# A change to a kernel

A Trainium2 kernel in raw Bass. Each change is traced through the code before it is run; then its result is given, and at the end why.

## The inputs

From the reference program:

~~~python
kernel_name = 'mk_lm_tower_d1_tok_ids512_r4_189e75'
~~~

The reference program's inputs, by name, type and shape:

~~~text
x: int32 [128, 128]
L0_tok_weight: float32 [12500, 128]
L0_tok_num_value: int32 [12500]
L0_tok_is_num: bool [12500]
L0_attn_Wq: float32 [128, 512]
L0_attn_Wkv: float32 [128, 1024]
L0_attn_scale: float32 [8]
L0_attn_mix_pre: float32 [8, 8]
L0_attn_mix_post: float32 [8, 8]
L0_attn_Wout: float32 [512, 128]
L0_attn_bout: float32 [128]
L0_ffn_Wr_sp: float32 [128, 8]
L0_ffn_br_sp: float32 [8]
L0_ffn_Wr_fq: float32 [128, 8]
L0_ffn_br_fq: float32 [8]
L0_ffn_Ws1: float32 [128, 512]
L0_ffn_bs1: float32 [512]
L0_ffn_Ws2: float32 [512, 128]
L0_ffn_bs2: float32 [128]
L0_ffn_W1_sp: float32 [8, 128, 512]
L0_ffn_b1_sp: float32 [8, 512]
L0_ffn_W2_sp: float32 [8, 512, 128]
L0_ffn_b2_sp: float32 [8, 128]
L0_ffn_W1_fq: float32 [8, 128, 512]
L0_ffn_b1_fq: float32 [8, 512]
L0_ffn_W2_fq: float32 [8, 512, 128]
L0_ffn_b2_fq: float32 [8, 128]
~~~

## The kernel

This version passes the check below. Parts that the changes do not touch are left out, as marked.

~~~python
# ... lines 1 to 4 stand in the diff
F32R = mybir.dt.float32r
BF16 = mybir.dt.bfloat16
I32 = mybir.dt.int32
U8 = mybir.dt.uint8
ALU = mybir.AluOpType
ACT = mybir.ActivationFunctionType
X_AXIS = mybir.AxisListType.X
P = 128
VOCAB, D = 12500, 128
B, N = 128, 128
TILES = B * N // P
H, DH = 8, 64
HD = H * DH
HC = HD // P
E, FF = 8, 512
FC = FF // P
CAP = 1280
ROWS = E * CAP
BANKS = 2
RE = BANKS * E
EPS = 1e-5
MASK_VAL = -1e-9
TWO_PI_HI = 6.28125
TWO_PI_LO = 0.0019353071795864769
INV_TWO_PI = 0.15915494309189535
# ... lines 30 to 35 stand in the diff
VR = VOCAB // VP
VC = 10
def need(eng, sem, count, most=None):
    if isinstance(count, int):
        if most is not None:
            count = min(count, most)
        if count <= 0:
            return
    eng.wait_ge(sem, count)
def need_apart(eng, sem, count):
    need(eng, sem, count)
    if not isinstance(count, int):
        eng.nop(nofuse=True)
class Chain:
    def __init__(self, eng, sem):
        self.eng, self.sem, self.n, self.at = eng, sem, 0, None
    def inc(self, ins):
        self.n += 1
        ins.then_inc(self.sem, 1)
    def wait(self, apart=False):
        if self.at is None:
            self.eng.wait_ge(self.sem, self.n)
        else:
            i, first, per, before = self.at
            self.eng.wait_ge(self.sem, i * per + (self.n - first * per))
            if apart:
                self.eng.nop(nofuse=True)
# ... lines 63 to 68 left out
        _, _, per, before = self.at
# ... lines 70 to 72 left out
def pipelined(eng, step, body, first, last, lead, end, chain=None, per=0):
# ... lines 74 to 84 left out
def build(nc, x, weight, num_value, is_num, Wq, Wkv, scale, mix_pre, mix_post, Wout, bout,
          Wr_sp, br_sp, Wr_fq, br_fq, Ws1, bs1, Ws2, bs2,
          W1_sp, b1_sp, W2_sp, b2_sp, W1_fq, b1_fq, W2_fq, b2_fq, out):
    table = nc.dram_tensor("table", (VOCAB, D), F32).ap()
    sent = [nc.dram_tensor(f"sent_{b}", (ROWS, D), F32).ap() for b in ("sp", "fq")]
    answered = [nc.dram_tensor(f"answered_{b}", (ROWS, D), F32).ap() for b in ("sp", "fq")]
    with ExitStack() as whole:
        def keep(name, shape, dt=F32):
            return whole.enter_context(nc.sbuf_tensor(name, shape, dt))
        ident = keep("ident", [P, P])
        h_sb = keep("h_sb", [P, TILES * D])
        ids = keep("ids", [P, B], I32)
        slots = keep("slots", [P, TILES * BANKS], I32)
        gates = keep("gates", [P, TILES * BANKS])
# ... lines 99 to 121 stand in the diff
    with ExitStack() as s:
        def sb(name, shape, dt=F32):
            return s.enter_context(nc.sbuf_tensor(name, shape, dt))
        def sem(name):
            return s.enter_context(nc.semaphore(name))
# ... lines 127 to 130 left out
        part = sb("part", [VP, 4, VR])
# ... lines 132 to 156 left out
        s_num, s_small, s_zero, s_put = sem("s_num"), sem("s_small"), sem("s_zero"), sem("s_put")
        s_row = [sem(f"s_row{k}") for k in range(2)]
        s_const, s_freq, s_angle, s_reduced, s_clamped = (sem("s_const"), sem("s_freq"), sem("s_angle"), sem("s_reduced"),
                                                          sem("s_clamped"))
# ... lines 161 to 167 stand in the diff
        for b in range(BANKS):
            z_t = sent[b].rearrange("(p n r) d -> n p (r d)", p=P, r=ZR)
            fills += [z_t[n] for n in range(ROWS // P // ZR)]
# ... lines 171 to 174 left out
        def _(sp):
            sp.dma_start(num_i[:, :], num_value.rearrange("(p r) -> p r", p=VP)).then_inc(s_num, 16)
            sp.dma_start(isn[:, :], is_num.rearrange("(p r) -> p r", p=VP)).then_inc(s_num, 16)
            for dst, src in ((idx_i[:, :], x), (wq[:, :], Wq), (wkv[:, :], Wkv),
                             (mix_src[:, HC:2 * HC, :], Wout.rearrange("(c p) n -> p c n", p=P)),
                             (pre[:, :], mix_pre), (postT[:, :], mix_post.rearrange("h g -> g h")),
                             (sc[:, :], scale.rearrange("(h o) -> h o", o=1))):
                sp.dma_start(dst, src, allow_slow_non_contiguous=True).then_inc(s_small, 16)
# ... lines 183 to 191 stand in the diff
            nc.gpsimd.memset(ident[:, :], 0.0).then_inc(s_const, 1)
            nc.gpsimd.memset(off_diag[:, :], 1).then_inc(s_const, 1)
            nc.gpsimd.memset(head_of[:, :], 1.0).then_inc(s_const, 1)
            nc.gpsimd.memset(minus[:, :], MASK_VAL).then_inc(s_const, 1)
            pool.wait_ge(s_const, 4)
            nc.gpsimd.affine_select(out=ident[:, :], in_=ident[:, :], compare_op=ALU.not_equal, fill=1.0,
                                    base=0, pattern=[[-1, P]], channel_multiplier=1).then_inc(s_const, 1)
            nc.gpsimd.affine_select(out=off_diag[:, :], in_=off_diag[:, :], compare_op=ALU.not_equal, fill=0,
                                    base=0, pattern=[[-1, P]], channel_multiplier=1).then_inc(s_const, 1)
            nc.gpsimd.affine_select(out=head_of[:, :], in_=head_of[:, :], compare_op=ALU.is_ge, fill=0.0,
                                    base=0, pattern=[[1, HD]], channel_multiplier=-DH).then_inc(s_const, 1)
            pool.wait_ge(s_const, 7)
            nc.gpsimd.affine_select(out=head_of[:, :], in_=head_of[:, :], compare_op=ALU.is_ge, fill=0.0,
                                    base=DH - 1, pattern=[[-1, HD]], channel_multiplier=DH).then_inc(s_const, 1)
            link = Chain(pool, s_p)
            def make_angle(c):
# ... lines 208 to 215 left out
                nc.gpsimd.tensor_scalar(t, t, 1.0, -ROUND, ALU.mult, ALU.add).then_inc(s_turned, 1)
            pool.wait_ge(s_freq, 3)
            for c in range(CHUNKS):
                need(pool, s_sine, c - 2)
# ... lines 220 to 225 stand in the diff
            act.wait_ge(s_turn, 1)
            link.inc(nc.scalar.activation(mix_src[:, 0:HC, :].rearrange("p c n -> p (c n)"), ps_t[0][:, :], ACT.Copy))
            link.inc(nc.scalar.activation(wkT[:, :, :].rearrange("p c n -> p (c n)"), ps_t[1][:, :], ACT.Copy))
# ... lines 229 to 231 left out
            for c in range(CHUNKS):
                if c < 2 * HC:
                    for g in range(H):
                        ins = nc.scalar.activation(mixed[:, c, g * D:(g + 1) * D], mix_src[:, c, :], ACT.Copy,
                                                   scale=mix_co[:, c, g:g + 1])
                    ins.then_inc(s_mixed, 1)
# ... lines 238 to 240 left out
                if c:
                    act.wait_ge(s_done, c)
                    act.dma_start(t_t[:, chunk(c - 1)], h_sb[0:VP, chunk(c - 1)]).then_inc(s_put, 16)
                if c in (HC + 1, CHUNKS - 1):
                    w = int(c == CHUNKS - 1)
                    act.wait_ge(s_M, w + 1)
                    nc.scalar.activation(mats["MN"[w] + "_hi"][:, :], (ps_m, ps_n)[w][:, :], ACT.Copy).then_inc(s_hi, 1)
            act.wait_ge(s_done, CHUNKS)
            act.dma_start(t_t[:, chunk(CHUNKS - 1)], h_sb[0:VP, chunk(CHUNKS - 1)]).then_inc(s_put, 16)
# ... lines 250 to 275 left out
        def _(dve):
# ... lines 277 to 301 left out
            for c in range(CHUNKS):
                a, t = angle[c % 3][:, :], turns[c % 2][:, :]
                dve.wait_ge(s_turned, c + 1)
                link(nc.vector.scalar_tensor_tensor(a, t, -TWO_PI_HI, a, ALU.mult, ALU.add))
                nc.vector.scalar_tensor_tensor(a, t, -TWO_PI_LO, a, ALU.mult, ALU.add).then_inc(s_reduced, 1)
# ... lines 307 to 310 left out
                if c == 1:
# ... lines 312 to 314 left out
                    for k in range(2):
                        link.inc(nc.vector.tensor_copy(masked[k][:, :].rearrange("p (g j) -> p g j", g=H),
                                                       diag[:, :].unsqueeze(2).to_broadcast([P, H, N])))
            dve.wait_ge(s_hi, 2)
# ... lines 319 to 330 stand in the diff
    LOGIT_COL, CUM_COL = D, D + BATCH * RE
    with ExitStack() as s:
        def sb(name, shape, dt=F32):
            return s.enter_context(nc.sbuf_tensor(name, shape, dt))
        def pb(name, cols):
# ... lines 336 to 341 stand in the diff
        xT_hi = sb("xT_hi", [P, 4, 2 * N], F32R)
        xT_lo = sb("xT_lo", [P, 4, 2 * N], F32R)
        w_hi = [sb(f"w_hi{k}", [P, 2, H, N], F32R) for k in range(2)]
        w_lo = [sb(f"w_lo{k}", [P, 2, H, N], F32R) for k in range(2)]
        nmax = [sb(f"nmax{k}", [P, H]) for k in range(2)]
        expd = [sb(f"expd{k}", [P, H * N]) for k in range(2)]
        total = [sb(f"total{k}", [P, H]) for k in range(4)]
        rtotal = [sb(f"rtotal{k}", [P, H]) for k in range(2)]
# ... lines 350 to 376 stand in the diff
        place = sb("place", [P, BATCH * BANKS])
        slot = sb("slot", [P, BATCH * BANKS])
        over = sb("over", [P, BATCH * BANKS])
        ps_s = pb("ps_s", H * N)
        ps_ut = pb("ps_ut", H * D)
        ps_w = [pb(f"ps_w{k}", 512) for k in range(2)]
        ps_x = pb("ps_x", 512)
        ps_o = pb("ps_o", 512)
# ... lines 385 to 391 stand in the diff
        block = s.enter_context(nc.Block())
        def live(i, k):
            return not isinstance(i, int) or 0 <= BODY * i + k < TILES
        def tile(i, k):
            return i * BODY + k
        def group(i, k):
            return i * (BODY // 2) + k // 2
        def quad(i, k):
            return i * (BODY // 4) + k // 4
        def batch(i, k):
            return i * (BODY // BATCH) + k // BATCH
        def landed(i, k):
# ... lines 404 to 431 stand in the diff
                    need(pool, S["rtot"], tile(i, k - 1))
                    need(pool, S["turned"], tile(i, k - 3))
                    nc.gpsimd.tensor_tensor(prob[k % 2][:, :].rearrange("p (g j) -> p g j", g=H),
# ... lines 435 to 437 left out
                if live(i, k + 10):
# ... lines 439 to 445 left out
                    need_apart(pool, S["resid"], tile(i, k + 3))
                    nc.gpsimd.indirect_dma_start(
                        got[(k + 10) % 8][:, :], None, table,
                        bass.IndirectOffsetOnAxis(ap=gi[((k + 10) // 4) % 2][:, (k + 10) % 4:(k + 10) % 4 + 1], axis=0),
                    ).then_inc(s_got[(k + 10) % 8], 16)
# ... lines 451 to 457 stand in the diff
                    if live(i, k - 8):
                        need(pool, S["stat2"], quad(i, k - 8) + 1)
                    need(pool, S["x_made"], group(i, k), GROUPS)
                    need(pool, S["x2"], group(i, k - 12), GROUPS)
                    if not isinstance(i, int):
                        pool.nop(nofuse=True)
# ... lines 464 to 470 stand in the diff
                        pool.wait_ge(s_zeroed, 16 * (BANKS * ROWS // P // 10))
                    need_apart(pool, S["routed"], batch(i, t) + 1)
                    late = isinstance(i, int) and tile(i, t) >= LATE
                    for b in range(1 if late else BANKS):
                        send(nc, sent, x2, to_row, t, b, s_sent[t // 2 % 8])
            pipelined(pool, step, BODY, FIRST, LAST, LEAD, END, link, PCHAIN)
            for k in range(8):
# ... lines 478 to 484 stand in the diff
                    need(pe, S["x2T"], quad(i, k - 12) + 1)
# ... lines 486 to 500 stand in the diff
                    m, b = k // 2, k % 2
                    need(pe, S["copied"], tile(i, k))
                    need(pe, S["w_lo"], group(i, k) * 4 + 4)
                    cols = slice(b * N, (b + 1) * N)
                    hi, lo = xT_hi[:, m % 4, cols], xT_lo[:, m % 4, cols]
                    for n, (lhs, rhs) in enumerate(((hi, w_hi), (hi, w_lo), (lo, w_hi))):
                        r = rhs[m % 2][:, b, :, :].rearrange("p g j -> p (g j)")
                        for half in range(2):
                            mm = nc.tensor.matmul(ps_s[:, half * 512:(half + 1) * 512], lhs,
                                                  r[:, half * 512:(half + 1) * 512], start=(n == 0), stop=(n == 2))
                    mm.then_inc(S["scored"], 1)
                if live(i, k - 3):
                    need(pe, S["normed"], tile(i, k - 2))
                    need(pe, S["u_out"], tile(i, k - 3))
                    for g in range(H):
                        mm = nc.tensor.transpose(ps_ut[:, g * N:(g + 1) * N], prob[(k - 3) % 2][:, g * N:(g + 1) * N], ident[:, :])
                    mm.then_inc(S["turned"], 1)
# ... lines 518 to 567 left out
        def _(act):
            def step(i, k):
# ... lines 570 to 591 left out
                    need(act, S["turned"], tile(i, k - 2))
                    need(act, S["pv"], tile(i, k - 4))
                    nc.scalar.activation(probT[(k - 3) % 2][:, :], ps_ut[:, :], ACT.Copy).then_inc(S["turn_out"], 1)
                if live(i, 2 * (k // 2 + 1)):
                    m = k // 2 + 1
                    for q in (2 * (k % 2), 2 * (k % 2) + 1):
                        need(act, S["w_made"], group(i, 2 * m) * 4 + q + 1)
                        need(act, S["scored"], tile(i, 2 * m) - 2)
                        nc.scalar.activation(w_hi[m % 2][:, :, 2 * q:2 * q + 2, :].rearrange("p b g j -> p g b j"),
                                             ps_w[q % 2][:, :].rearrange("p (g b j) -> p g b j", g=2, b=2),
                                             ACT.Copy).then_inc(S["w_hi"], 1)
                if k % 2 and live(i, k + 3):
# ... lines 604 to 606 left out
                    nc.scalar.activation(xT_hi[:, ((k + 3) // 2) % 4, :], ps_x[:, 0:2 * N], ACT.Copy).then_inc(S["xhi"], 1)
                if live(i, k - 1):
                    exps(range(3, 8)).then_inc(S["expd"], 1)
                if k % BATCH == 1 and live(i, k - 17):
                    need(act, S["gate_in"], batch(i, k - 17) + 1)
                    nc.scalar.activation(expo[:, :], work[:, :], ACT.Exp).then_inc(S["gate_exp"], 1)
            pipelined(act, step, BODY, FIRST, LAST, LEAD, END)
# ... lines 614 to 621 stand in the diff
                return t[:, :].unsqueeze(2).to_broadcast([P, BATCH * BANKS, E])
            def step(i, k):
# ... lines 624 to 628 left out
                if j == 0 and live(i, k - 12):
                    c = (k - 12) % BATCH * RE
# ... lines 631 to 637 stand in the diff
                                            ps_o[:, CUM_COL:CUM_COL + (BATCH + 1) * RE].rearrange("p (t e) -> p t e", e=RE),
                                            carry[:, :].unsqueeze(1).to_broadcast([P, BATCH + 1, RE]), ALU.add).then_inc(S["cum_out"], 1)
# ... lines 640 to 652 left out
                if live(i, 2 * (k // 2 + 1)):
                    m = k // 2 + 1
                    for q in (2 * (k % 2), 2 * (k % 2) + 1):
                        need(dve, S["w_hi"], group(i, 2 * m) * 4 + q + 1)
                        dst, hi = (w[m % 2][:, :, 2 * q:2 * q + 2, :].rearrange("p b g j -> p g b j") for w in (w_lo, w_hi))
                        nc.vector.tensor_tensor(dst, ps_w[q % 2][:, :].rearrange("p (g b j) -> p g b j", g=2, b=2),
                                                hi.bitcast(F32), ALU.subtract).then_inc(S["w_lo"], 1)
# ... lines 660 to 693 left out
                    need(dve, S["resid"], tile(i, k - 3))
# ... lines 695 to 708 left out
                    nc.vector.tensor_tensor(xT_lo[:, c, :], ps_x[:, 0:2 * N], xT_hi[:, c, :].bitcast(F32), ALU.subtract).then_inc(S["xlo"], 1)
# ... lines 710 to 718 left out
            def router(i, k):
# ... lines 720 to 728 left out
                    nc.vector.tensor_tensor(by_expert(work), by_expert(logits), over_experts(top), ALU.subtract).then_inc(S["gate_in"], 1)
# ... lines 730 to 740 left out
                if at == 2:
# ... lines 742 to 745 left out
                    link.wait()
# ... lines 747 to 751 left out
                if at == 3:
                    link.wait()
# ... lines 754 to 756 left out
                    link.wait()
# ... lines 758 to 761 left out
                    yield
                    link.wait()
# ... lines 764 to 791 stand in the diff
        res = [sb(f"res{k}", [P, 2, D]) for k in range(2)]
        back = [sb(f"back{k}", [P, D]) for k in range(8)] if which else []
        back_i = [sb(f"back_i{k}", [P, 8], I32) for k in range(4)]
        part = [sb(f"part{k}", [P, 2, D]) for k in range(2)]
# ... lines 796 to 807 stand in the diff
        def live(i, k):
            return not isinstance(i, int) or 0 <= BODY * i + k < GROUPS
        def group(i, k):
            return i * BODY + k
        def expert(i, k):
            return i * 2 + k // EACH if routed else 0
        def opens(k):
# ... lines 815 to 820 stand in the diff
        def tile(i, t):
            return i * (BODY * TILES // GROUPS) + t
        def round_of(i, t, ring):
            return i * (BODY * TILES // GROUPS // ring) + t // ring
        def dram_rows(t, i, k):
            return t[bass.ds(group(i, k) * G, G), :].rearrange("(s p) d -> p s d", p=P)
        @block.sync
        def _(sp):
            if which == 0:
# ... lines 830 to 853 stand in the diff
                    sp.dma_start(dst, res[(k - 1) % 2][:, :, :]).then_inc(s_put[(k - 1) % 2], 16)
            pipelined(sp, step, BODY, FIRST, LAST, 4, GROUPS + 2)
            for k in range(2):
                sp.wait_ge(s_put[k], 16 * GROUPS // 2)
        @block.tensor
        def _(pe):
            def step(i, k):
# ... lines 861 to 880 stand in the diff
                    mm.then_inc(S["up"], 1)
                if live(i, k - 1):
                    c, w = (k - 1) % 2, side(k - 1)
                    need(pe, S["gelu"], group(i, k))
                    need(pe, S["out"], group(i, k) - 2)
# ... lines 886 to 892 stand in the diff
        def _(act):
            def step(i, k):
                if live(i, k + 1):
# ... lines 896 to 898 left out
                    nc.scalar.activation(xT_hi[c][:, :], ps_x[c][:, 0:G], ACT.Copy).then_inc(S["xhi"], 1)
                if live(i, k):
                    c = k % 2
# ... lines 902 to 922 stand in the diff
                        t = tile(i, 2 * (k + 2) + b)
                        ins = nc.vector.tensor_scalar(rows[k % 2][:, b, :], h_sb[:, bass.ds(t * D, D)],
                                                      norm2[:, bass.ds(t * 2, 1)], norm2[:, bass.ds(t * 2 + 1, 1)],
                                                      ALU.subtract, ALU.mult)
                    ins.then_inc(S["rows"], 1)
                if live(i, k + 1):
                    c = (k + 1) % 2
                    need(dve, S["xhi"], group(i, k) + 2)
                    nc.vector.tensor_tensor(xT_lo[c][:, :], ps_x[c][:, 0:G], xT_hi[c][:, :].bitcast(F32), ALU.subtract).then_inc(S["xlo"], 1)
                if which == 1 and live(i, k - 1):
                    for t in gathered(k - 1):
# ... lines 934 to 936 left out
                        nc.vector.scalar_tensor_tensor(a, back[t % 8][:, :], gates[:, bass.ds(n * 2, 1)], a,
                                                       ALU.mult, ALU.add).then_inc(S["added"], 1)
                if live(i, k - 1):
                    c = (k - 1) % 2
                    if which == 2:
                        need(dve, S["out"], group(i, k) - 2)
                        for b in range(2):
# ... lines 944 to 946 left out
                            ins = nc.vector.scalar_tensor_tensor(part[c][:, b, :], back[t % 8][:, :], gates[:, bass.ds(n * 2 + 1, 1)],
                                                                 acc[:, bass.ds(n * D, D)], ALU.mult, ALU.add)
                        ins.then_inc(S["part"], 1)
                    need(dve, S["down"], group(i, k))
                    need(dve, s_put[c], (i * (BODY // 2) + (k - 1) // 2) * 16)
                    if which == 2:
# ... lines 953 to 959 stand in the diff
        @block.gpsimd
        def _(pool):
            if which == 0:
                pool.wait_ge(S["index"], 16)
                per = TILES // 16
                with pool.Fori(0, 16) as i:
                    at = bass.ds(i * (per * D), per * D)
                    nc.gpsimd.tensor_tensor(acc[:, at].rearrange("p (t d) -> p t d", t=per),
                                            h_sb[:, at].rearrange("p (t d) -> p t d", t=per),
                                            part[0][:, 0, :].unsqueeze(1).to_broadcast([P, per, D]), ALU.add).then_inc(S["added"], 1)
# ... lines 970 to 972 left out
                pool.wait_ge(S["late"], 16 * (TILES - LATE))
                return
            bank = which - 1
# ... lines 976 to 1014 left out
~~~

## The check

Each version is built for the chip and then run in the instruction-level simulator with its race detector on. The run must end, and the outputs must be finite and agree with the reference within bounds. A version can fail by a data race, a semaphore race, a deadlock, NaN or inf, wrong values, a read of memory that it has not written, or a refusal by the build. The simulator fills memory that was never written with NaN and refuses most reads of bytes that still belong to an earlier tile.

## Change 1, to the kernel above

~~~diff
--- before.py
+++ after.py
@@ -1,4 +1,5 @@
 from contextlib import ExitStack
+from types import SimpleNamespace
 import concourse.bass as bass
 from concourse import mybir
 F32 = mybir.dt.float32
@@ -30,6 +31,9 @@
 ROUND = 12582912.0
 PI_BELOW = 3.1415925
 DROPPED = 1 << 20
+GROUP = 2 * P
+EACH = CAP // GROUP
+RING = EACH
 BATCH = 8
 LATE = TILES - 2 * BATCH
 VP = 125
@@ -99,23 +103,59 @@
         x2 = [keep(f"x2_{k}", [P, D]) for k in range(16)]
         to_row = [keep(f"to_row{k}", [P, BATCH * BANKS], I32) for k in range(2)]
         norm2 = keep("norm2", [P, TILES * 2])
+        banks = ((W1_sp, b1_sp, W2_sp, b2_sp), (W1_fq, b1_fq, W2_fq, b2_fq), (Ws1, bs1, Ws2, bs2))
+        first = expert_slot(keep, 0)
+        first.loaded, first.s_hi, first.s_lo = (whole.enter_context(nc.semaphore(n)) for n in ("w_loaded", "w_hi", "w_lo"))
         with ExitStack() as s:
             zeros = s.enter_context(nc.sbuf_tensor("zeros", [P, 10 * D], F32))
             s_zeroed = s.enter_context(nc.semaphore("s_zeroed"))
+            C = router_constants(lambda n, shape, dt=F32: s.enter_context(nc.sbuf_tensor(n, shape, dt)))
             mats = {n: s.enter_context(nc.sbuf_tensor(n, [P, H * D], F32R))
                     for n in ("M_hi", "M_lo", "N_hi", "N_lo")}
             masked = [s.enter_context(nc.sbuf_tensor(f"masked{k}", [P, H * N], F32)) for k in range(2)]
             off_diag = s.enter_context(nc.sbuf_tensor("off_diag", [P, N], I32))
             setup(nc, x, weight, num_value, is_num, Wq, Wkv, scale, mix_pre, mix_post, Wout,
-                  table, sent, ident, ids, mats, masked, off_diag, h_sb, zeros, s_zeroed)
-            attention(nc, bout, Wr_sp, br_sp, Wr_fq, br_fq, table, sent, ident, h_sb, ids, slots,
+                  bout, Wr_sp, br_sp, Wr_fq, br_fq, table, sent, ident, ids, mats, masked, off_diag, h_sb, zeros,
+                  s_zeroed, C)
+            attention(nc, banks[0], first, C, table, sent, ident, h_sb, ids, slots,
                       gates, norm2, x2, to_row, mats, masked, off_diag, s_zeroed)
         acc = keep("acc", [P, TILES * D])
-        for which, weights in enumerate(((W1_sp, b1_sp, W2_sp, b2_sp), (W1_fq, b1_fq, W2_fq, b2_fq), (Ws1, bs1, Ws2, bs2))):
-            feed_forward(nc, which, *weights, bs2, sent, x2, to_row, answered, ident, h_sb, slots, gates, norm2, acc,
-                         out.rearrange("b n d -> (b n) d"))
+        rows = [keep(f"rows{k}", [P, 2, D]) for k in range(RING)]
+        s_in = [whole.enter_context(nc.semaphore(f"in{k}")) for k in range(RING)]
+        for which in range(3):
+            feed_forward(nc, which, banks, first, bs2, sent, x2, to_row, answered, ident, h_sb, slots, gates, norm2, acc,
+                         rows, s_in, out.rearrange("b n d -> (b n) d"))
+def router_constants(sb):
+    return SimpleNamespace(
+        power=sb("power", [P, 8]), wr=sb("wr", [P, RE]), br_b=sb("br_b", [P, RE]), bout_b=sb("bout_b", [P, D]),
+        tri=sb("tri", [P, P], BF16),
+        ones=sb("ones", [P, P], BF16),
+        rank=sb("rank", [P, E]), rank_i=sb("rank_i", [P, E], I32),
+        chosen=sb("chosen", [P, (BATCH + 1) * RE], BF16),
+        carry=sb("carry", [P, RE]),
+        mv1=[sb(f"mv1_{k}", [P, 4, 2]) for k in range(2)],
+        mv2=[sb(f"mv2_{k}", [P, 4, 2]) for k in range(2)],
+        var=sb("var", [P, 8]))
+def expert_slot(sb, k):
+    return SimpleNamespace(w1=sb(f"w1_{k}", [P, FF]), w1_hi=sb(f"w1_hi{k}", [P, FF], F32R), w1_lo=sb(f"w1_lo{k}", [P, FF], F32R),
+                           w2=sb(f"w2_{k}", [P, FC, D]), b1_c=sb(f"b1_{k}", [P, FC]), b2_b=sb(f"b2_{k}", [P, D]))
+def load_expert(sp, weights, e, slot, sem):
+    W1, b1, W2, b2 = weights
+    if len(W1.shape) == 3:
+        W1, b1, W2, b2 = (t[bass.ds(e, 1)] for t in weights)
+        src = (W1.rearrange("o d f -> (o d) f"), b1.rearrange("o (c p) -> p (o c)", p=P),
+               W2.rearrange("o (c p) d -> p (o c) d", p=P), b2.to_broadcast([P, D]))
+    else:
+        src = (W1, b1.rearrange("(c p) -> p c", p=P), W2.rearrange("(c p) d -> p c d", p=P),
+               b2.rearrange("(o d) -> o d", o=1).to_broadcast([P, D]))
+    for dst, one in zip((slot.w1[:, :], slot.b1_c[:, :], slot.w2[:, :, :], slot.b2_b[:, :]), src):
+        sp.dma_start(dst, one, allow_slow_non_contiguous=True).then_inc(sem, 16)
+def split_expert(nc, dve, slot, s_hi, s_lo, count):
+    nc.vector.tensor_copy(slot.w1_hi[:, :], slot.w1[:, :]).then_inc(s_hi, 1)
+    dve.wait_ge(s_hi, count)
+    nc.vector.tensor_tensor(slot.w1_lo[:, :], slot.w1[:, :], slot.w1_hi[:, :].bitcast(F32), ALU.subtract).then_inc(s_lo, 1)
 def setup(nc, x, weight, num_value, is_num, Wq, Wkv, scale, mix_pre, mix_post, Wout,
-          table, sent, ident, ids, mats, masked, off_diag, h_sb, zeros, s_zeroed):
+          bout, Wr_sp, br_sp, Wr_fq, br_fq, table, sent, ident, ids, mats, masked, off_diag, h_sb, zeros, s_zeroed, C):
     CH = VC * D
     CHUNKS = VR // VC
     ZR = zeros.shape[1] // D
@@ -161,7 +201,7 @@
         s_sine, s_done, s_turn, s_mixed, s_M, s_hi = (sem("s_sine"), sem("s_done"), sem("s_turn"), sem("s_mixed"),
                                                       sem("s_M"), sem("s_hi"))
         s_coef, s_coefd, s_v, s_a = sem("s_coef"), sem("s_coefd"), sem("s_v"), sem("s_a")
-        s_p, s_turned = sem("s_p"), sem("s_turned")
+        s_p, s_turned, s_rank = sem("s_p"), sem("s_turned"), sem("s_rank")
         w_t = weight.rearrange("(p r) d -> p (r d)", p=VP)
         t_t = table.rearrange("(p r) d -> p (r d)", p=VP)
         fills = []
@@ -183,9 +223,15 @@
             for c in range(CHUNKS):
                 need(sp, s_row[c % 2], 16 * (c // 2))
                 sp.dma_start(h_sb[0:VP, chunk(c)], w_t[:, chunk(c)]).then_inc(s_row[c % 2], 16)
+            for dst, src in ((C.wr[:, 0:E], Wr_sp), (C.wr[:, E:RE], Wr_fq),
+                             (C.br_b[:, 0:E], br_sp.rearrange("(o e) -> o e", o=1).to_broadcast([P, E])),
+                             (C.br_b[:, E:RE], br_fq.rearrange("(o e) -> o e", o=1).to_broadcast([P, E])),
+                             (C.bout_b[:, :], bout.rearrange("(o e) -> o e", o=1).to_broadcast([P, D]))):
+                sp.dma_start(dst, src).then_inc(s_small, 16)
             sp.wait_ge(s_zero, 1)
             for fill in fills:
                 sp.dma_start(fill, zeros[:, :]).then_inc(s_zeroed, 16)
+            sp.wait_ge(s_small, 192)
         @block.gpsimd
         def _(pool):
             nc.gpsimd.iota(freq_i[:, :], [[1, D]], base=1, channel_multiplier=0).then_inc(s_freq, 1)
@@ -220,6 +266,14 @@
                 make_angle(c)
                 if c == 1:
                     nc.gpsimd.memset(zeros[:, :], 0.0).then_inc(s_zero, 1)
+            for t, value in ((C.power, -0.5), (C.ones, 1.0), (C.tri, 1.0), (C.carry, 0.0), (C.chosen, 0.0), (C.var, 1.0)):
+                link.inc(nc.gpsimd.memset(t[:, :], value))
+            for m in (*C.mv1, *C.mv2):
+                link.inc(nc.gpsimd.memset(m[:, :, :], 1.0))
+            link.wait()
+            nc.gpsimd.iota(C.rank_i[:, :], [[-1, E]], base=E, channel_multiplier=0).then_inc(s_rank, 1)
+            link(nc.gpsimd.affine_select(out=C.tri[:, :], in_=C.tri[:, :], compare_op=ALU.is_ge, fill=0.0,
+                                         base=0, pattern=[[1, P]], channel_multiplier=-1))
         @block.scalar
         def _(act):
             link = Chain(act, s_a)
@@ -319,12 +373,14 @@
             for ps, m in ((ps_m, "M"), (ps_n, "N")):
                 link.inc(nc.vector.tensor_tensor(mats[m + "_lo"][:, :], ps[:, :], mats[m + "_hi"][:, :].bitcast(F32), ALU.subtract))
             put_sines(CHUNKS - 1)
+            dve.wait_ge(s_rank, 1)
+            link(nc.vector.tensor_copy(C.rank[:, :], C.rank_i[:, :]))
 def send(nc, sent, x2, to_row, t, b, sem):
     c = (t % BATCH) * BANKS + b
     nc.gpsimd.indirect_dma_start(
         sent[b], bass.IndirectOffsetOnAxis(ap=to_row[(t // BATCH) % 2][:, c:c + 1], axis=0),
         x2[t % 16][:, :], None, bounds_check=ROWS - 1, oob_is_err=False).then_inc(sem, 16)
-def attention(nc, bout, Wr_sp, br_sp, Wr_fq, br_fq, table, sent, ident, h_sb, ids, slots, gates, norm2,
+def attention(nc, bank, first, C, table, sent, ident, h_sb, ids, slots, gates, norm2,
               x2, to_row, mats, masked, off_diag, s_zeroed):
     BODY, FIRST, LAST, LEAD, END = 16, 2, 7, 12, TILES + 21
     GROUPS, QUADS = TILES // 2, TILES // 4
@@ -336,6 +392,7 @@
             return s.enter_context(nc.psum_tensor(name, [P, cols], F32))
         def sem(name):
             return s.enter_context(nc.semaphore(name))
+        chosen, carry, rank, mv1, mv2, var = C.chosen, C.carry, C.rank, C.mv1, C.mv2, C.var
         got = [sb(f"got{k}", [P, D]) for k in range(8)]
         gi = [sb(f"gi{k}", [P, 4], I32) for k in range(2)]
         x1 = [sb(f"x1_{k}", [P, 2 * D]) for k in range(2)]
@@ -350,27 +407,14 @@
         prob = [sb(f"prob{k}", [P, H * N]) for k in range(2)]
         probT = [sb(f"probT{k}", [P, H * N]) for k in range(2)]
         u = [sb(f"u{k}", [P, H * D]) for k in range(2)]
-        bout_b = sb("bout_b", [P, D])
         x2T = sb("x2T", [P, 4 * N])
         stat = [sb(f"stat{k}", [P, 6]) for k in range(8)]
-        mv1 = [sb(f"mv1_{k}", [P, 4, 2]) for k in range(2)]
-        mv2 = [sb(f"mv2_{k}", [P, 4, 2]) for k in range(2)]
-        var = sb("var", [P, 8])
         rstd = [sb(f"rstd{k}", [P, 8]) for k in range(2)]
-        power = sb("power", [P, 8])
-        wr = sb("wr", [P, RE])
-        br_b = sb("br_b", [P, RE])
-        tri = sb("tri", [P, P], BF16)
-        ones = sb("ones", [P, P], BF16)
-        rank = sb("rank", [P, E])
-        rank_i = sb("rank_i", [P, E], I32)
         logits = sb("logits", [P, BATCH * RE])
         work = sb("work", [P, BATCH * RE])
         work2 = sb("work2", [P, BATCH * RE])
         expo = sb("expo", [P, BATCH * RE])
-        chosen = sb("chosen", [P, (BATCH + 1) * RE], BF16)
         counts = sb("counts", [P, (BATCH + 1) * RE])
-        carry = sb("carry", [P, RE])
         top = sb("top", [P, BATCH * BANKS])
         gate = sb("gate", [P, BATCH * BANKS])
         key = sb("key", [P, BATCH * BANKS])
@@ -385,7 +429,7 @@
         names = ("scored", "copied", "maxed", "expd", "rtot", "normed", "turned", "turn_out", "u_made", "u_out",
                  "pv", "h1", "w_made", "w_hi", "w_lo", "x_made", "x_turned", "xhi", "xlo", "stat1", "stat2",
                  "rstd", "x2", "x2_turned", "x2T", "logit", "logit_out", "chosen", "cum", "cum_out", "routed",
-                 "gate_in", "gate_exp", "resid", "const", "cload", "chain", "pchain")
+                 "gate_in", "gate_exp", "resid", "chain", "pchain")
         S = {n: sem("a_" + n) for n in names}
         s_got = [sem(f"a_got{k}") for k in range(8)]
         s_sent = [sem(f"a_sent{k}") for k in range(8)]
@@ -404,28 +448,10 @@
             return (i * (BODY // 8) + k // 8 + 1) * 16
         @block.sync
         def _(sp):
-            sp.dma_start(wr[:, 0:E], Wr_sp).then_inc(S["cload"], 16)
-            sp.dma_start(wr[:, E:RE], Wr_fq).then_inc(S["cload"], 16)
-            sp.dma_start(br_b[:, 0:E], br_sp.rearrange("(o e) -> o e", o=1).to_broadcast([P, E])).then_inc(S["cload"], 16)
-            sp.dma_start(br_b[:, E:RE], br_fq.rearrange("(o e) -> o e", o=1).to_broadcast([P, E])).then_inc(S["cload"], 16)
-            sp.dma_start(bout_b[:, :], bout.rearrange("(o e) -> o e", o=1).to_broadcast([P, D])).then_inc(S["cload"], 16)
+            load_expert(sp, bank, 0, first, first.loaded)
         @block.gpsimd
         def _(pool):
             link = Chain(pool, S["pchain"])
-            link.inc(nc.gpsimd.memset(power[:, :], -0.5))
-            link.inc(nc.gpsimd.memset(ones[:, :], 1.0))
-            link.inc(nc.gpsimd.memset(tri[:, :], 1.0))
-            link.inc(nc.gpsimd.iota(rank_i[:, :], [[-1, E]], base=E, channel_multiplier=0))
-            link.inc(nc.gpsimd.memset(carry[:, :], 0.0))
-            link.inc(nc.gpsimd.memset(chosen[:, :], 0.0))
-            for m in (*mv1, *mv2):
-                link.inc(nc.gpsimd.memset(m[:, :, :], 1.0))
-            link.wait()
-            link(nc.gpsimd.affine_select(out=tri[:, :], in_=tri[:, :], compare_op=ALU.is_ge, fill=0.0,
-                                         base=0, pattern=[[1, P]], channel_multiplier=-1))
-            pool.wait_ge(S["cload"], 80)
-            nc.gpsimd.memset(var[:, :], 1.0).then_inc(S["const"], 1)
-            pool.wait_ge(S["const"], 1)
             def step(i, k):
                 j = k % 4
                 if live(i, k - 2):
@@ -451,7 +477,7 @@
                 if live(i, k + 7):
                     pool.wait_ge(s_got[(k + 7) % 8], landed(i, k + 7))
                     nc.gpsimd.tensor_tensor(h_sb[:, bass.ds(tile(i, k + 7) * D, D)], got[(k + 7) % 8][:, :],
-                                            bout_b[:, :], ALU.add).then_inc(S["resid"], 1)
+                                            C.bout_b[:, :], ALU.add).then_inc(S["resid"], 1)
                 if j == 0 and (live(i, k + 4) or live(i, k - 8)):
                     if live(i, k + 4):
                         need(pool, S["stat1"], quad(i, k + 4) + 1)
@@ -464,7 +490,7 @@
                     m1, m2 = mv1[(k // 4 + 1) % 2], mv2[(k // 4) % 2]
                     link.inc(nc.gpsimd.tensor_scalar(var[:, 0:4], m1[:, :, 1], 1.0, EPS, ALU.mult, ALU.add))
                     link(nc.gpsimd.tensor_scalar(var[:, 4:8], m2[:, :, 1], 1.0, EPS, ALU.mult, ALU.add))
-                    nc.gpsimd.tensor_tensor(rstd[(k // 4) % 2][:, :], var[:, :], power[:, :], ALU.pow).then_inc(S["rstd"], 1)
+                    nc.gpsimd.tensor_tensor(rstd[(k // 4) % 2][:, :], var[:, :], C.power[:, :], ALU.pow).then_inc(S["rstd"], 1)
                 if live(i, k - 21):
                     t = k - 21
                     if isinstance(i, int) and t == 0:
@@ -478,7 +504,6 @@
                 pool.wait_ge(s_sent[k], TILES // 16 * 64 - 32)
         @block.tensor
         def _(pe):
-            pe.wait_ge(S["const"], 1)
             def step(i, k):
                 j = k % 4
                 if j == 0 and live(i, k - 12):
@@ -486,15 +511,15 @@
                     need(pe, S["h1"], tile(i, k - 4), TILES)
                     for b in range(4):
                         c = LOGIT_COL + ((k - 12) % BATCH + b) * RE
-                        mm = nc.tensor.matmul(ps_o[:, c:c + RE], x2T[:, b * N:(b + 1) * N], wr[:, :], start=True, stop=True)
+                        mm = nc.tensor.matmul(ps_o[:, c:c + RE], x2T[:, b * N:(b + 1) * N], C.wr[:, :], start=True, stop=True)
                     mm.then_inc(S["logit"], 1)
                 if k % BATCH == 2 and live(i, k - 18):
                     need(pe, S["chosen"], batch(i, k - 18) + 1)
                     need(pe, S["h1"], tile(i, k - 4), TILES)
                     end = CUM_COL + (BATCH + 1) * RE
-                    nc.tensor.matmul(ps_o[:, CUM_COL:end], tri[:, :], chosen[:, :], start=True, stop=False)
+                    nc.tensor.matmul(ps_o[:, CUM_COL:end], C.tri[:, :], chosen[:, :], start=True, stop=False)
                     for d in range(1, BATCH + 1):
-                        mm = nc.tensor.matmul(ps_o[:, CUM_COL + d * RE:end], ones[:, :], chosen[:, 0:(BATCH + 1 - d) * RE],
+                        mm = nc.tensor.matmul(ps_o[:, CUM_COL + d * RE:end], C.ones[:, :], chosen[:, 0:(BATCH + 1 - d) * RE],
                                               start=False, stop=(d == BATCH))
                     mm.then_inc(S["cum"], 1)
                 if live(i, k):
@@ -614,8 +639,6 @@
         @block.vector
         def _(dve):
             link = Chain(dve, S["chain"])
-            dve.wait_ge(S["const"], 1)
-            link(nc.vector.tensor_copy(rank[:, :], rank_i[:, :]))
             def by_expert(t):
                 return t[:, :].rearrange("p (n e) -> p n e", e=E)
             def over_experts(t):
@@ -631,7 +654,7 @@
                     need(dve, S["logit"], quad(i, k - 12) + 1)
                     nc.vector.tensor_tensor(logits[:, c:c + 4 * RE].rearrange("p (t e) -> p t e", t=4),
                                             ps_o[:, LOGIT_COL + c:LOGIT_COL + c + 4 * RE].rearrange("p (t e) -> p t e", t=4),
-                                            br_b[:, :].unsqueeze(1).to_broadcast([P, 4, RE]), ALU.add).then_inc(S["logit_out"], 1)
+                                            C.br_b[:, :].unsqueeze(1).to_broadcast([P, 4, RE]), ALU.add).then_inc(S["logit_out"], 1)
                 if k % BATCH == 2 and live(i, k - 18):
                     need(dve, S["cum"], batch(i, k - 18) + 1)
                     nc.vector.tensor_tensor(counts[:, :].rearrange("p (t e) -> p t e", e=RE),
@@ -764,28 +787,24 @@
                     link.inc(nc.vector.tensor_copy(slots[:, bass.ds(c, BATCH * BANKS)], slot[:, :]))
                     nc.vector.tensor_tensor(to_row[((k - 19) // BATCH) % 2][:, :], slot[:, :], over[:, :], ALU.add).then_inc(S["routed"], 1)
             pipelined(dve, step, BODY, FIRST, LAST, LEAD, END, link, VCHAIN)
+            dve.wait_ge(first.loaded, 64)
+            split_expert(nc, dve, first, first.s_hi, first.s_lo, 1)
             link.wait()
-def feed_forward(nc, which, W1, b1, W2, b2, bs2, sent, x2, to_row, answered, ident, h_sb, slots, gates, norm2, acc, out):
+def feed_forward(nc, which, banks, first, bs2, sent, x2, to_row, answered, ident, h_sb, slots, gates, norm2, acc,
+                 rows, s_in, out):
     routed = which < 2
     name = ("sp", "fq", "sh")[which]
-    G = 2 * P
-    EACH = ROWS // E // G if routed else B * N // G
-    GROUPS = EACH * E if routed else EACH
+    G = GROUP
+    GROUPS = EACH * E if routed else B * N // G
     BODY, FIRST, LAST = (2 * EACH, 1, GROUPS // (2 * EACH) - 1) if routed else (4, 1, GROUPS // 4 - 1)
-    RING = EACH if routed else 2
     LOADS = 64
+    BEFORE = which * E
     with ExitStack() as s:
         def sb(n, shape, dt=F32):
             return s.enter_context(nc.sbuf_tensor(f"{name}_{n}", shape, dt))
         def sem(n):
             return s.enter_context(nc.semaphore(f"{name}_{n}"))
-        w1 = [sb(f"w1_{k}", [P, FF]) for k in range(2)]
-        w1_hi = [sb(f"w1_hi{k}", [P, FF], F32R) for k in range(2)]
-        w1_lo = [sb(f"w1_lo{k}", [P, FF], F32R) for k in range(2)]
-        w2 = [sb(f"w2_{k}", [P, FC, D]) for k in range(2)]
-        b1_c = [sb(f"b1_{k}", [P, FC]) for k in range(2)]
-        b2_b = [sb(f"b2_{k}", [P, D]) for k in range(2)]
-        rows = [sb(f"rows{k}", [P, 2, D]) for k in range(RING)]
+        slot = [first, expert_slot(sb, 1) if routed else None]
         xT_hi = [sb(f"xT_hi{k}", [P, G], F32R) for k in range(2)]
         xT_lo = [sb(f"xT_lo{k}", [P, G], F32R) for k in range(2)]
         hid = [sb(f"hid{k}", [P, FC, G]) for k in range(2)]
@@ -796,12 +815,12 @@
         ps_x = [s.enter_context(nc.psum_tensor(f"{name}_ps_x{k}", [P, 512], F32)) for k in range(2)]
         ps_h = [s.enter_context(nc.psum_tensor(f"{name}_ps_h{k}", [P, FC, G], F32)) for k in range(2)]
         ps_o = [s.enter_context(nc.psum_tensor(f"{name}_ps_o{k}", [P, 512], F32)) for k in range(2)]
-        S = {n: sem(n) for n in ("w_hi", "w_lo", "rows", "turned", "xhi", "xlo", "up", "gelu", "down", "part",
+        S = {n: sem(n) for n in ("rows", "turned", "xhi", "xlo", "up", "gelu", "down", "part",
                                  "out", "added", "index")}
         if which == 0:
             S["late"] = sem("late")
-        s_w = [sem(f"w{k}") for k in range(2)]
-        s_in = [sem(f"in{k}") for k in range(RING)] if routed else []
+        S["w_hi"], S["w_lo"] = first.s_hi, first.s_lo
+        s_w = [first.loaded, sem("loaded")]
         s_put = [sem(f"put{k}") for k in range(2)]
         s_back = [sem(f"back{k}") for k in range(8)] if which else []
         block = s.enter_context(nc.Block())
@@ -815,6 +834,10 @@
             return k % EACH == 0
         def side(w):
             return (w // EACH) % 2 if routed else 0
+        def opening(i, a):
+            return routed and opens(a) and (not isinstance(i, int) or 0 < BODY * i + a <= GROUPS)
+        def loads(i, a):
+            return (i + a // (2 * EACH) + 1 + (which * E // 2 if side(a) == 0 else 0)) * LOADS
         def gathered(k):
             per = BODY * 2 if which == 2 else BODY * TILES // GROUPS
             return range(k * per // BODY, (k + 1) * per // BODY)
@@ -830,24 +853,21 @@
                 sp.dma_start(part[0][:, 0, :], bs2.rearrange("(o d) -> o d", o=1).to_broadcast([P, D])).then_inc(S["index"], 16)
             def step(i, k):
                 a = k + 4
-                if opens(a) and live(i, a):
-                    e, c = expert(i, a), side(a)
-                    need(sp, S["w_lo"], e - 1)
+                if opening(i, a):
+                    need(sp, S["w_lo"], expert(i, a) - 1 + BEFORE)
                     need_apart(sp, S["down"], group(i, a) - EACH)
                     need_apart(sp, S["out"], group(i, a) - EACH)
-                    src = [t[bass.ds(e, 1)] for t in (W1, b1, W2, b2)] if routed else [W1, b1, W2, b2]
-                    if routed:
-                        src = [src[0].rearrange("o d f -> (o d) f"), src[1].rearrange("o (c p) -> p (o c)", p=P),
-                               src[2].rearrange("o (c p) d -> p (o c) d", p=P), src[3].to_broadcast([P, D])]
+                    if isinstance(i, int) and group(i, a) == GROUPS:
+                        load_expert(sp, banks[which + 1], 0, slot[0], s_w[0])
                     else:
-                        src = [src[0], src[1].rearrange("(c p) -> p c", p=P), src[2].rearrange("(c p) d -> p c d", p=P),
-                               src[3].rearrange("(o d) -> o d", o=1).to_broadcast([P, D])]
-                    for dst, one in zip((w1[c][:, :], b1_c[c][:, :], w2[c][:, :, :], b2_b[c][:, :]), src):
-                        sp.dma_start(dst, one, allow_slow_non_contiguous=True).then_inc(s_w[c], 16)
-                if routed and live(i, k + 4):
-                    need(sp, S["turned"], group(i, k + 4) - RING + 1)
-                    sp.dma_start(rows[(k + 4) % RING][:, :, :],
-                                 dram_rows(sent[which], i, k + 4)).then_inc(s_in[(k + 4) % RING], 16)
+                        load_expert(sp, banks[which], expert(i, a), slot[side(a)], s_w[side(a)])
+                if routed and live(i, a) and not (which == 1 and isinstance(i, int) and group(i, a) < 4):
+                    need(sp, S["turned"], group(i, a) - RING + 1)
+                    sp.dma_start(rows[a % RING][:, :, :], dram_rows(sent[which], i, a)).then_inc(s_in[a % RING], 16)
+                if which == 0 and isinstance(i, int) and 0 <= group(i, a) - GROUPS < 4:
+                    sp.wait_ge(S["turned"], group(i, a) - RING + 1)
+                    sp.wait_ge(S["late"], 16 * (TILES - LATE))
+                    sp.dma_start(rows[a % RING][:, :, :], dram_rows(sent[1], i, a - GROUPS)).then_inc(s_in[a % RING], 16)
                 if live(i, k - 1):
                     need(sp, S["out"], group(i, k))
                     dst = dram_rows(answered[which], i, k - 1) if routed else dram_rows(out, i, k - 1)
@@ -861,20 +881,20 @@
                 if live(i, k + 1):
                     c = (k + 1) % 2
                     if routed:
-                        pe.wait_ge(s_in[(k + 1) % RING], (i * (BODY // RING) + (k + 1) // RING + 1) * 16)
+                        pe.wait_ge(s_in[(k + 1) % RING], (i * (BODY // RING) + (k + 1) // RING + 1 + which * GROUPS // RING) * 16)
                     else:
                         need(pe, S["rows"], group(i, k + 1) + 1)
                     need(pe, S["xlo"], group(i, k))
                     for b in range(2):
-                        mm = nc.tensor.transpose(ps_x[c][:, b * P:(b + 1) * P], rows[(k + 1) % RING][:, b, :], ident[:, :])
+                        mm = nc.tensor.transpose(ps_x[c][:, b * P:(b + 1) * P], rows[(k + 1) % (RING if routed else 2)][:, b, :], ident[:, :])
                     mm.then_inc(S["turned"], 1)
                 if live(i, k):
                     c, w = k % 2, side(k)
                     need(pe, S["xlo"], group(i, k) + 1)
-                    need(pe, S["w_lo"], expert(i, k) + 1)
+                    need(pe, S["w_lo"], expert(i, k) + 1 + BEFORE)
                     need(pe, S["gelu"], group(i, k) - 1)
                     for f in range(FC):
-                        hi, lo = w1_hi[w][:, f * P:(f + 1) * P], w1_lo[w][:, f * P:(f + 1) * P]
+                        hi, lo = slot[w].w1_hi[:, f * P:(f + 1) * P], slot[w].w1_lo[:, f * P:(f + 1) * P]
                         nc.tensor.matmul(ps_h[c][:, f, :], hi, xT_hi[c][:, :], start=True, stop=False)
                         nc.tensor.matmul(ps_h[c][:, f, :], lo, xT_hi[c][:, :], start=False, stop=False)
                         mm = nc.tensor.matmul(ps_h[c][:, f, :], hi, xT_lo[c][:, :], start=False, stop=True)
@@ -886,7 +906,7 @@
                     for b in range(2):
                         for f in range(FC):
                             mm = nc.tensor.matmul(ps_o[c][:, b * D:(b + 1) * D], hid[c][:, f, b * P:(b + 1) * P],
-                                                  w2[w][:, f, :], start=(f == 0), stop=(f == FC - 1))
+                                                  slot[w].w2[:, f, :], start=(f == 0), stop=(f == FC - 1))
                     mm.then_inc(S["down"], 1)
             pipelined(pe, step, BODY, FIRST, LAST, 4, GROUPS + 2)
         @block.scalar
@@ -902,21 +922,17 @@
                     need(act, S["up"], group(i, k) + 1)
                     need(act, S["down"], group(i, k) - 1)
                     for f in range(FC):
-                        ins = nc.scalar.activation(hid[c][:, f, :], ps_h[c][:, f, :], ACT.Gelu, bias=b1_c[side(k)][:, f:f + 1])
+                        ins = nc.scalar.activation(hid[c][:, f, :], ps_h[c][:, f, :], ACT.Gelu, bias=slot[side(k)].b1_c[:, f:f + 1])
                     ins.then_inc(S["gelu"], 1)
             pipelined(act, step, BODY, FIRST, LAST, 4, GROUPS + 2)
         @block.vector
         def _(dve):
             def step(i, k):
                 a = k + 2
-                if opens(a) and live(i, a):
-                    c = side(a)
-                    e = expert(i, a)
-                    dve.wait_ge(s_w[c], (i + a // EACH // 2 + 1) * LOADS if routed else LOADS)
+                if opening(i, a):
+                    dve.wait_ge(s_w[side(a)], loads(i, a))
                     need(dve, S["up"], group(i, a) - EACH)
-                    nc.vector.tensor_copy(w1_hi[c][:, :], w1[c][:, :]).then_inc(S["w_hi"], 1)
-                    dve.wait_ge(S["w_hi"], e + 1)
-                    nc.vector.tensor_tensor(w1_lo[c][:, :], w1[c][:, :], w1_hi[c][:, :].bitcast(F32), ALU.subtract).then_inc(S["w_lo"], 1)
+                    split_expert(nc, dve, slot[side(a)], S["w_hi"], S["w_lo"], expert(i, a) + 1 + BEFORE)
                 if not routed and live(i, k + 2):
                     need(dve, S["turned"], group(i, k) + 1)
                     for b in range(2):
@@ -953,7 +969,7 @@
                         need(dve, S["part"], group(i, k))
                         plus = part[c][:, :, :]
                     else:
-                        plus = b2_b[side(k - 1)][:, :].unsqueeze(1).to_broadcast([P, 2, D])
+                        plus = slot[side(k - 1)].b2_b[:, :].unsqueeze(1).to_broadcast([P, 2, D])
                     nc.vector.tensor_tensor(res[c][:, :, :], ps_o[c][:, 0:G].rearrange("p (b d) -> p b d", b=2), plus,
                                             ALU.add).then_inc(S["out"], 1)
             pipelined(dve, step, BODY, FIRST, LAST, 4, GROUPS + 2)
~~~

### Trace

1. The hunks, in order.
- Constants: `GROUP` = 256, `EACH` = 1280/256 = 5, `RING` = 5.
- `build`: the `first` weight slot and its three semaphores live for the whole kernel. `C` holds router constants. `rows` and `s_in` are shared by the three feed-forward passes.
- New helpers: `router_constants`, `expert_slot`, `load_expert`, `split_expert`.
- `setup`: a new `s_rank`, five more DMAs on `s_small`, and `sp.wait_ge(s_small, 192)`. Pool memsets, `iota` and `affine_select` are added, and a DVE copy to `C.rank`.
- `attention`: the constant loads and the `const`/`cload` waits go. SP loads expert 0, and DVE splits it at the end.
- `feed_forward`: new counts for `w_hi`, `w_lo`, `s_w` and `s_in`, and prefetch of the next bank's weights and of `sent[1]` rows.

2. Space in attention, per partition. The keeps are `h_sb` 65536, `ident` 512, `ids` 512, `slots` and `gates` 2048, `x2` 8192, `to_row` 128 and `norm2` 1024, in all 77952. `zeros` 5120, `mats` 16384, `masked` 8192 and `off_diag` 512 bring 108160. `first` is 4·2048+16+512 = 8720, giving 116880, and `C` is under 1.8 KiB. Attention's own tiles are `got` 4096, `gi` 32, `x1` 2048, `xT` 8192, `w_hi`/`w_lo` 32768, `expd`, `prob`, `probT` and `u` 32768, `x2T` 2048, and about 3.5 KiB of small ones, near 85.5 KB. The total is about 204.2 KB. The Trainium skill's SBUF page gives about 208 KiB usable (212992), so it fits by over 8 KB. Setup's total cannot be formed, because its allocations are left out.

3. Constants: who writes them before the first read? `C.power`, `ones`, `tri`, `carry`, `chosen`, `var` and the `mv` tiles are memset in `setup`, and `link.wait()` precedes the `affine_select` on `C.tri`. `C.rank_i` comes from an `iota` with `s_rank`, and DVE does `dve.wait_ge(s_rank, 1)` before copying. `wr`, `br_b` and `bout_b` come by the new DMAs, and SP ends with a wait for 192 = 12·16, so all have landed when the setup block ends. The removed `const` and `cload` waits are covered by that block end.

4. Weight counts, pass 0. Attention loads expert 0: four DMAs of 16, `first.loaded` = 64; DVE waits 64 and splits, so `w_hi` = `w_lo` = 1. `opening` takes groups 5, 10, ..., 40. Group 5: side 1, `loads` = 64 on the fresh semaphore. Group 10: side 0, (0+1+1)·64 = 128, the second load of `first`. Group 40: 5·64 = 320, the fifth. The split waits at group 40 for `s_hi` 8+1 = 9, the ninth split. Reuse: for expert e, SP waits `w_lo` ≥ e−1, `down` and `out` ≥ group−5, which covers expert e−2. This closes.

5. Pass 1 and pass 2. Group 10 of pass 1: (0+1+1+4)·64 = 384, the sixth load of `first`. PE needs `w_lo` ≥ 0+1+8 = 9 for expert 0, which pass 0 made. Pass 2 needs 0+1+16 = 17, and 1+8+8 = 17 splits have been made. The numbers agree.

6. Prefetched rows. In pass 0, groups 40 to 43 go to `rows[0..3]`. Group 40 waits `turned` ≥ 36, and group 35 was the last user of slot 0. `sp.wait_ge(S["late"], 256)` orders the last writes of `sent[1]`. Each `s_in` has 8 increments in pass 0; pass 1's first wait is (0+0+1+8)·16 = 144, the ninth. SP skips groups 0 to 3 in pass 1 and starts with group 4 in slot 4. Could the `late` wait deadlock? In the printed lines pool waits for `index`, which SP issues at the start; the late sends themselves are in lines left out. Nothing printed closes a cycle.

7. Back to `setup`, `s_small`. The old use is the loop over `idx_i`, `wq`, `wkv`, `mix_src`, `pre`, `postT`, `sc`: seven DMAs, total 112. The new loop puts five DMAs on the same semaphore, total 192. What separates the groups on SP? Only `need(sp, s_row[c % 2], 16 * (c // 2))` and the row loads, with CHUNKS = 10. For c = 0 and 1 there is no wait; for c = 8 and 9 the wait is 64. These wait on row-load DMAs, not on `s_small`.

8. Do those row waits imply the seven have landed? The Trainium skill's DMA page says completion is not FIFO per issuing engine, and that two DMAs in flight on one semaphore can fill each other's count. So `wkv` or `postT`, issued with `allow_slow_non_contiguous=True`, may be unfinished while `C.wr` and `C.br_b` add their 16s.

9. Does anyone wait on `s_small` below 192? The waits are in lines left out, but ACT scales by coefficients and copies transposes of data these seven DMAs bring, and `s_small` is the only semaphore they increment. Their consumers therefore likely wait on it, themselves or through another engine. Those lines are untouched by the diff, and before the change the most the semaphore could reach was 112, so every such wait is at most 112. SP's new `wait_ge(s_small, 192)` comes at the end, after the fills, and protects only the block's exit.

10. By hand: six of the old DMAs finished give 96; `C.wr[:, 0:E]` finished gives 112. A consumer waiting for 112 passes while the seventh old tile is still being written. No engine's progress holds the five new DMAs behind the consumers' waits: the row loads into `h_sb` depend on nothing but themselves. The suspicion stands.

11. Weighing. The feed-forward counts, slots and prefetches agree, and the space sum that can be formed fits. The fault met first lies in `setup`: old waits of at most 112 on a semaphore that five unordered increments now also raise. It is structural rather than a matter of timing, so a detector of semaphore races should report it before any stale value shows. A stale read of a tile still landing is the second form of the same fault. The residual doubt is that the waiting lines themselves are not printed. The forecast is a semaphore race on `s_small`.

Verdict before the run: it fails with a semaphore race (chance of passing: 14 in 100).

### Result

The version failed with a semaphore race.

~~~text
SemaphoreRace: SP (I-79) increments semaphore 105:s_small from 112 to 128 and is not ordered after DVE (I-399)'s wait for it >= 112, which can be met by SP (I-54) (incremented it to 16), SP (I-55) (incremented it to 32), SP (I-56) (incremented it to 48), SP (I-57) (incremented it to 64), SP (I-58) (incremented it to 80), SP (I-59) (incremented it to 96), SP (I-60) (incremented it to 112) and also by SP (I-55) (incremented it to 32), SP (I-56) (incremented it to 48), SP (I-57) (incremented it to 64), SP (I-58) (incremented it to 80), SP (I-59) (incremented it to 96), SP (I-60) (incremented it to 112) and this update: on hardware the wait may pass after either.
~~~

## Trying a fix

Steps 7 to 10 found this. SP (I-54) to (I-60) are the seven old loads, SP (I-79) a new router load taking `s_small` from 112 to 128 without order after DVE (I-399)'s wait for 112. The router loads need their own semaphore, counted to 80.

~~~diff
--- before.py
+++ after.py
@@ -202,5 +202,5 @@
                                                       sem("s_M"), sem("s_hi"))
         s_coef, s_coefd, s_v, s_a = sem("s_coef"), sem("s_coefd"), sem("s_v"), sem("s_a")
-        s_p, s_turned, s_rank = sem("s_p"), sem("s_turned"), sem("s_rank")
+        s_p, s_turned, s_rank, s_router = sem("s_p"), sem("s_turned"), sem("s_rank"), sem("s_router")
         w_t = weight.rearrange("(p r) d -> p (r d)", p=VP)
         t_t = table.rearrange("(p r) d -> p (r d)", p=VP)
@@ -228,9 +228,9 @@
                              (C.br_b[:, E:RE], br_fq.rearrange("(o e) -> o e", o=1).to_broadcast([P, E])),
                              (C.bout_b[:, :], bout.rearrange("(o e) -> o e", o=1).to_broadcast([P, D]))):
-                sp.dma_start(dst, src).then_inc(s_small, 16)
+                sp.dma_start(dst, src).then_inc(s_router, 16)
             sp.wait_ge(s_zero, 1)
             for fill in fills:
                 sp.dma_start(fill, zeros[:, :]).then_inc(s_zeroed, 16)
-            sp.wait_ge(s_small, 192)
+            sp.wait_ge(s_router, 80)
         @block.gpsimd
         def _(pool):
~~~

With the patch `s_small` ends at 112, so only the seven old loads can satisfy the wait for 112. `s_router` receives five increments of 16, and SP waits for all 80 before the block ends. One more semaphore and no SBUF are used. The weight and row counts of `feed_forward` agree by recount; a second fault in left-out lines, which the early stop would have hidden, is the main risk. Chance of passing: 86 in 100.

The patched version passed the check.

The run confirms that separating the five router loads removes the race; a chip run was not made. This cures the fault: `s_small` stops at 112 again, and `s_router` reaches 5·16 = 80 before SP leaves the block. It adds no order between the old and new loads and gives up no part of the change, at the price of one semaphore. No other printed place needs the same repair.

## Why change 1 failed

An increment that a wait did not count is safe if it is ordered after that wait or after the increments that the wait counted. The message shows the first order missing, and the printed SP code supplies neither. Before the change the waited value was the final total, so no subset of loads could meet it. On a chip a consumer could read a tile still landing, though the row loads in between may make that rare.

The trace in hindsight. Steps 7 to 10 decided it. Step 9 rested on left-out waits and inferred a bound of at most 112; the message settles the doubt with a DVE wait at exactly that value.

Step 6 is false in "Each `s_in` has 8 increments in pass 0": the prefetch of groups 40 to 43 is issued in pass 0 too, so `s_in[0]` to `s_in[3]` get 9 and `s_in[4]` gets 8. The wait of 144, the ninth, is right. Step 6's doubt about the late sends rested on left-out lines; the patched version keeps that code and passed.

To carry over. When a change adds increments to a semaphore already in use, check each older wait on it: if a new increment is ordered neither after that wait nor after the increments that the wait counts, it can stand in for one of them.
